# A change to a kernel

A Trainium2 kernel in raw Bass. Each change is traced through the code before it is run; then its result is given, and at the end why.

## The inputs

From the reference program:

~~~python
kernel_name = 'mk_gnn_resnorm_d2_gnn_r8_ee3a6b'
~~~

The reference program's inputs, by name, type and shape:

~~~text
x: float32 [6250, 512]
src: int32 [100000]
dst: int32 [100000]
L0_gnn_w_self: float32 [512, 512]
L0_gnn_w_neigh: float32 [512, 512]
L0_gnn_bias: float32 [512]
L0_gnn_gamma: float32 [512]
L0_gnn_beta: float32 [512]
L1_gnn_W_l: float32 [512, 512]
L1_gnn_b_l: float32 [512]
L1_gnn_W_r: float32 [512, 512]
L1_gnn_gamma: float32 [512]
L1_gnn_beta: float32 [512]
~~~

## The kernel

This version passes the check below. Lines that stand in the diff are not repeated here, as marked.

~~~python
from contextlib import ExitStack
# ... lines 2 to 7 stand in the diff
AX_X = mybir.AxisListType.X
N, E, D = 6250, 100000, 512
EPS = 1e-5
PN = 125
NT = N // PN
# ... lines 13 to 25 stand in the diff
    c = np.zeros((128, C_ALL), np.float32)
    p = np.arange(128)
    c[:, C_ID:C_ID + 128] = np.eye(128)
    c[:, C_IOTA:C_IOTA + 128] = p
    thr = np.where(p < HI, PN * p, PN * (p - HI + 1))
    c[:, C_THR:C_THR + 128] = thr
    c[:, C_TRI:C_TRI + 128] = p[None, :] < p[:, None]
    c[:, C_ONE:C_ONE + 128] = 1.0
    c[:, C_THRC] = thr
    c[:, C_BASE:C_BASE + NT] = PN * np.arange(NT)
    c[:, C_DUMP] = N + p
    c[:, C_EPS] = EPS
    return c
def wait(eng, sem, value):
    if not isinstance(value, int) or value > 0:
        eng.wait_ge(sem, value)
def hold(eng, sem, value, tick):
# ... lines 43 to 54 stand in the diff
            return ctx.enter_context(nc.sbuf_tensor(name, shape, dt))
        def pb(name, shape, dt=F32):
            return ctx.enter_context(nc.psum_tensor(name, shape, dt))
        def sem(name):
            return ctx.enter_context(nc.semaphore(name))
        cst = sb("cst", [128, C_ALL])
        w = sb("w", [128, 2, 2, KC, D])
        vec = sb("vec", [128, 6, D])
# ... lines 63 to 93 stand in the diff
        agg = sb("agg", [128, 2, D])
        aT = sb("aT", [128, 2, KC, 128])
        ext = sb("ext", [125, DX])
        cntm = sb("cntm", [128, 2])
        rcnt = sb("rcnt", [128, 2])
        rcall = sb("rcall", [128, NT])
        hb = sb("hb", [128, D])
        hn = sb("hn", [128, D])
        hg = sb("hg", [128, D])
        ha = sb("ha", [128, D])
        u = sb("u", [128, D])
        st = sb("st", [128, 2, 6])
        mv = sb("mv", [128, 2, 2])
        sd = sb("sd", [128, 3])
        rstd = sb("rstd", [128, 4])
        x1o = sb("x1o", [128, 2, D])
        hs = sb("hs", [128, D])
        h1o = sb("h1o", [128, 2, D])
        gi = sb("gi", [125, 2], I32)
        gf = sb("gf", [125, 1])
        grow = sb("grow", [125, DX])
        gold = sb("gold", [125, DX])
        same = sb("same", [125, 125])
# ... lines 117 to 123 stand in the diff
        psH = pb("psH", [128, 2, D])
        psS = pb("psS", [128, D])
        s_const, s_w, s_vec, s_dall = sem("s_const"), sem("s_w"), sem("s_vec"), sem("s_dall")
        s_pad, s_drow, s_tick, s_link = sem("s_pad"), sem("s_drow"), sem("s_tick"), sem("s_link")
        s_before, s_rowi, s_startc, s_falls, s_flagr, s_flag = [sem("s_" + n) for n in ("before", "rowi", "startc", "falls", "flagr", "flag")]
        s_pcount, s_pstart, s_pfalls, s_pflag = [sem("s_p" + n) for n in ("count", "start", "falls", "flag")]
        s_win = [sem(f"s_win{k}") for k in range(2)]
        s_idx = sem("s_idx")
# ... lines 132 to 137 stand in the diff
        s_cnt, s_rc, s_rca = sem("s_cnt"), sem("s_rc"), sem("s_rca")
        s_agg, s_at, s_aT = sem("s_agg"), sem("s_at"), sem("s_aT")
        s_ext, s_extu = sem("s_ext"), sem("s_extu")
        s_h = sem("s_h")
        s_hb, s_st, s_mv, s_rs, s_hn, s_hg, s_ha, s_u = [sem("s_" + n) for n in ("hb", "st", "mv", "rs", "hn", "hg", "ha", "u")]
        s_st2, s_mv2, s_rs2, s_x1, s_v1, s_rs3, s_hs, s_h1 = [sem("s_" + n) for n in ("st2", "mv2", "rs2", "x1", "v1", "rs3", "hs", "h1")]
        s_sd, s_sd2, s_sd3 = sem("s_sd"), sem("s_sd2"), sem("s_sd3")
        s_stx = [sem(f"s_stx{k}") for k in range(2)]
        s_sth = [sem(f"s_sth{k}") for k in range(2)]
        s_base, s_extz, s_zero, s_gi, s_gr, s_gf, s_gd, s_same, s_gs, s_gnew, s_gto, s_gout, s_gone = [
            sem("s_" + n) for n in ("base", "extz", "zero", "gi", "gr", "gf", "gd", "same", "gs", "gnew", "gto", "gout", "gone")]
        s_gstep = sem("s_gstep")
        block = ctx.enter_context(nc.Block())
        table = [x, h1]
        T = NT
        @block.sync
        def _(sp):
            sp.dma_start(cst[:, :], consts).then_inc(s_const, 16)
            sp.dma_start(dall[:, 0:ER], dst.rearrange("(p e) -> p e", p=125)).then_inc(s_dall, 16)
            sp.wait_ge(s_pad, 1)
            with nc.allow_non_contiguous_dma(reason="one column of the next row's first edges"):
                sp.dma_start(dall[0:124, ER:ER + 1],
                             dst.rearrange("(p e) -> p e", p=125)[1:125, 0:1]).then_inc(s_dall, 16)
            sp.dma_start(vec[:, :, :], vecs.rearrange("p (v d) -> p v d", v=6)).then_inc(s_vec, 16)
            sp.dma_start(w[:, :, :, :, :].rearrange("p l s c d -> p (l s c d)"), wT).then_inc(s_w, 16)
            sp.wait_ge(s_flag, 1)
            flag = sp.value_load(flagi[0:1, 0:1], min_val=0, max_val=1)
            def load_window(t, k, j):
                hold(sp, s_win[k], 32 * j, s_tick)
                at = sp.value_load(starti[0:1, bass.ds(t, 1)], min_val=0, max_val=E - CAP)
                sp.dma_start(wsrc[:, bass.ds(t * CH, CH)],
# ... lines 169 to 174 stand in the diff
                    hold(sp, s_xt, t + L * T - 1, s_tick)
                    sp.dma_start(xs[0:PN, k, :], table[L][bass.ds(t * PN, PN), :]).then_inc(s_xs[k], 16)
                    if L == 1:
# ... lines 178 to 184 stand in the diff
                        sp.dma_start(ext[:, :], sums[bass.ds(t * PN, PN), :]).then_inc(s_ext, 16)
                def store(t, k, j):
                    hold(sp, s_x1, t + L * T + 1, s_tick)
                    sp.dma_start((x1 if L == 0 else out)[bass.ds(t * PN, PN), :], x1o[0:PN, k, :]).then_inc(s_stx[k], 16)
                    if L == 0:
                        hold(sp, s_h1, t + 1, s_tick)
                        sp.dma_start(h1[bass.ds(t * PN, PN), :], h1o[0:PN, k, :]).then_inc(s_sth[k], 16)
                if L == 1:
                    for k in range(2):
                        sp.wait_ge(s_sth[k], 16 * (NT // 2))
                        sp.wait_ge(s_stx[k], 16 * (NT // 2))
                with sp.If(flag):
                    if L == 0:
                        sp.wait_ge(s_extz, 1)
                    else:
                        sp.wait_ge(s_ext, 16 * NT)
                        sp.wait_ge(s_extz, 2)
                    with sp.Fori(0, NT + 1) as i:
                        sp.dma_start(sums[bass.ds(i * PN, PN), :], ext[:, :]).then_inc(s_zero, 16)
                        hold(sp, s_zero, 16 * (i + 1 + L * (NT + 1)), s_tick)
                    with sp.Fori(0, GT) as g:
                        sp.dma_start(gi[:, 0:1], src[bass.ds(g * 125, 125)].rearrange("(p c) -> p c", c=1)).then_inc(s_gi, 16)
                        sp.dma_start(gi[:, 1:2], dst[bass.ds(g * 125, 125)].rearrange("(p c) -> p c", c=1)).then_inc(s_gi, 16)
                        hold(sp, s_gone, g + L * GT + 1, s_tick)
                tile(0, 0, 0)
                tile(1, 1, 0)
                store(0, 0, 0)
                with sp.Fori(1, NT // 2) as i:
                    tile(2 * i, 0, i)
                    store(2 * i - 1, 1, i - 1)
                    tile(2 * i + 1, 1, i)
                    store(2 * i, 0, i)
                store(NT - 1, 1, NT // 2 - 1)
            for k in range(2):
                sp.wait_ge(s_stx[k], 16 * NT)
        @block.gpsimd
        def _(pool):
            pool.memset(dall[:, ER:ER + 1], 1 << 20).then_inc(s_pad, 1)
            hold(pool, s_rowi, 1, s_tick)
            pool.indirect_dma_start(drow[:, :], None, dst.rearrange("(p e) -> p e", p=125),
                                    bass.IndirectOffsetOnAxis(ap=rowi[:, 0:1], axis=0)).then_inc(s_drow, 16)
            hold(pool, s_flag, 1, s_tick)
            flag = pool.value_load(flagi[0:1, 0:1], min_val=0, max_val=1)
            for L in range(2):
                if L == 1:
                    for k in range(2):
                        hold(pool, s_sth[k], 16 * (NT // 2), s_tick)
                with pool.If(flag):
                    hold(pool, s_zero, 16 * (NT + 1) * (L + 1), s_tick)
                    with pool.Fori(0, GT) as g:
                        n = g + L * GT
                        hold(pool, s_gi, 32 * (n + 1), s_tick)
                        pool.indirect_dma_start(grow[:, 0:D], None, table[L],
                                                bass.IndirectOffsetOnAxis(ap=gi[:, 0:1], axis=0)).then_inc(s_gr, 16)
                        pool.indirect_dma_start(gold[:, :], None, sums,
                                                bass.IndirectOffsetOnAxis(ap=gi[:, 1:2], axis=0)).then_inc(s_gr, 16)
                        hold(pool, s_gnew, n + 1, s_tick)
                        hold(pool, s_gto, n + 1, s_tick)
                        pool.indirect_dma_start(sums, bass.IndirectOffsetOnAxis(ap=gto[:, 0:1], axis=0),
                                                gold[:, :], None).then_inc(s_gout, 16)
                        hold(pool, s_gout, 16 * (n + 1), s_tick)
                        pool.sem_inc(s_gone, 1)
                def tile(t, k, j):
                    if L == 0:
                        hold(pool, s_win[k], 32 * (j + 1), s_tick)
                    hold(pool, s_desc, (t + L * T - 1) * CH, s_tick)
# ... lines 251 to 268 stand in the diff
            pe.matmul(psX[:, 0, 0:1], ones[0:1, :], flags[:, 2:3], start=True, stop=True).then_inc(s_pflag, 1)
            pe.wait_ge(s_flag, 1)
            flag = pe.value_load(flagi[0:1, 0:1], min_val=0, max_val=1)
            pe.wait_ge(s_w, 16)
            pe.wait_ge(s_base, 1)
            for L in range(2):
                with pe.If(flag):
                    with pe.Fori(0, GT) as g:
                        n = g + L * GT
                        pe.wait_ge(s_gf, n + 1)
                        pe.matmul(psS[0:125, 0:125], gf[:, 0:1].to_broadcast([125, 125]), ident[0:125, 0:125],
                                  start=True, stop=True).then_inc(s_gd, 1)
# ... lines 281 to 364 stand in the diff
            def link(ins):
                linked[0] += 1
                ins.then_inc(s_link, 1)
# ... lines 368 to 373 stand in the diff
                            ALU.is_gt).then_inc(s_before, 1)
            v.wait_ge(s_pcount, 1)
            link(v.tensor_scalar(rowf[:, :], psS[:, 0:1], 124.0, None, ALU.min))
            v.tensor_copy(rowi[:, :], rowf[:, :]).then_inc(s_rowi, 1)
            v.wait_ge(s_drow, 16)
            link(v.tensor_copy(drowf[:, :], drow[:, :]))
            link(v.tensor_scalar(drowl[:, :], drowf[:, :], cst[:, C_THRC:C_THRC + 1], None, ALU.is_lt))
            link(v.tensor_reduce(below[:, :], drowl[:, :], AX_X, ALU.add))
            v.scalar_tensor_tensor(out=startc[:, :], in0=rowf[:, :], scalar=float(ER), in1=below[:, :],
                                   op0=ALU.mult, op1=ALU.add).then_inc(s_startc, 1)
# ... lines 384 to 392 stand in the diff
            link(v.tensor_scalar(flags[:, 1:2], longest[:, :], CAP + 0.5, None, ALU.is_gt))
            v.tensor_tensor(flags[:, 2:3], flags[:, 0:1], flags[:, 1:2], ALU.max).then_inc(s_flagr, 1)
            v.wait_ge(s_flagr, 1)
# ... lines 396 to 402 stand in the diff
            v.wait_ge(s_vec, 16)
            def general(L):
                v.memset(ext[:, :], 0.0).then_inc(s_extz, 1)
                with v.Fori(0, GT) as g:
                    n = g + L * GT
                    v.wait_ge(s_gi, 32 * (n + 1))
                    v.tensor_copy(gf[:, :], gi[:, 1:2]).then_inc(s_gf, 1)
                    v.wait_ge(s_gd, n + 1)
                    v.tensor_scalar(same[:, :], psS[0:125, 0:125], gf[:, 0:1], None, ALU.is_equal).then_inc(s_same, 1)
                    v.wait_ge(s_same, n + 1)
                    v.tensor_tensor(mask[:, :], same[:, :], cst[0:125, C_TRI:C_TRI + 125], ALU.mult).then_inc(s_gstep, 1)
                    v.wait_ge(s_gstep, 5 * n + 1)
                    v.tensor_reduce(rank[:, 0:1], mask[:, :], AX_X, ALU.max).then_inc(s_gstep, 1)
                    v.tensor_tensor(rank[:, 1:2], cst[0:125, C_DUMP:C_DUMP + 1], gf[:, :], ALU.subtract).then_inc(s_gstep, 1)
                    v.wait_ge(s_gstep, 5 * n + 3)
                    v.tensor_tensor(rank[:, 2:3], rank[:, 0:1], rank[:, 1:2], ALU.mult).then_inc(s_gstep, 1)
                    v.wait_ge(s_gstep, 5 * n + 4)
                    v.tensor_tensor(gto[:, :], rank[:, 2:3], gf[:, :], ALU.add).then_inc(s_gto, 1)
# ... lines 421 to 427 stand in the diff
                with v.If(flag):
                    if L == 1:
                        v.wait_ge(s_extu, NT)
                    general(L)
                def keys(t, k, j):
                    n = t + L * T
                    if L == 0:
                        v.wait_ge(s_win[k], 32 * (j + 1))
                    wait(v, s_used, (n - 1) * CH)
                    v.tensor_tensor(key[:, k, :], wdst[:, bass.ds(t * CH, CH)],
                                    base[:, bass.ds(t, 1)].to_broadcast([128, CH]), ALU.subtract).then_inc(s_key, 1)
# ... lines 439 to 456 stand in the diff
                        v.reciprocal(rcnt[0:PN, k:k + 1], cntm[0:PN, k:k + 1]).then_inc(s_rc, 1)
# ... lines 458 to 518 stand in the diff
    import concourse.bacc as bacc
    from concourse.bass_utils import run_bass_kernel_spmd
    w = np.stack([np.asarray(a) for a in (L0_gnn_w_self, L0_gnn_w_neigh, L1_gnn_W_r, L1_gnn_W_l)])
    w = w.reshape(2, 2, D, KC, 128).transpose(4, 0, 1, 3, 2)
    vecs = np.stack([np.asarray(a) for a in (L0_gnn_bias, L0_gnn_gamma, L0_gnn_beta, L1_gnn_gamma, L1_gnn_beta,
                                             L1_gnn_b_l)])
    arrays = {
        "x": np.ascontiguousarray(x), "src": np.ascontiguousarray(src), "dst": np.ascontiguousarray(dst),
        "wT": np.ascontiguousarray(w.reshape(128, 4 * KC * D)),
        "vecs": np.ascontiguousarray(np.broadcast_to(vecs.reshape(1, 6 * D), (128, 6 * D))),
        "consts": constants(np),
    }
    nc = bacc.Bacc("TRN2", target_bir_lowering=False, num_devices=1)
    ins = [nc.dram_tensor(n, a.shape, mybir.dt.from_np(a.dtype), kind="ExternalInput").ap() for n, a in arrays.items()]
    out = nc.dram_tensor("out", (N, D), F32, kind="ExternalOutput").ap()
    h1 = nc.dram_tensor("h1", (N, D), F32, kind="Internal").ap()
    x1 = nc.dram_tensor("x1", (N, D), F32, kind="Internal").ap()
    sums = nc.dram_tensor("sums", (N + PN, DX), F32, kind="Internal").ap()
    build(nc, *ins, out, h1, x1, sums)
    r = run_bass_kernel_spmd(nc, [arrays], core_ids=[0])
    return r.results[0]["out"]
~~~

## The check

Each version is built for the chip and then run in the instruction-level simulator with its race detector on. The run must end, and the outputs must be finite and agree with the reference within bounds. A version can fail by a data race, a semaphore race, a deadlock, NaN or inf, wrong values, a read of memory that it has not written, or a refusal by the build. The simulator fills memory that was never written with NaN and refuses most reads of bytes that still belong to an earlier tile. The race detector takes semaphore waits and drains, with what follows from them, as order. Queue order serves between TensorE's matmuls and transposes, except in the row-tile case below; on another engine it does not order a compute instruction's write after an earlier compute instruction's read, whatever the distance. It also counts as data races, when nothing orders them, two engines on one PSUM bank and 32-partition quadrant, reads included; two matmuls from different row tiles of one tiling mode into one bank and quadrant; and two Pool instructions in which different Q7 cores both read or both write the same 16 partitions, the cores being counted from each operand's start partition. A wait on an engine's compute instruction covers its earlier compute instructions. Most reads of SBUF or PSUM bytes last written under another tensor's name are refused, padding included.

## Change 1, to the kernel above

~~~diff
--- before.py
+++ after.py
@@ -2,6 +2,7 @@
 import concourse.bass as bass
 from concourse import mybir
 F32 = mybir.dt.float32
+F32R = mybir.dt.float32r
 I32 = mybir.dt.int32
 ALU = mybir.AluOpType
 ACT = mybir.ActivationFunctionType
@@ -13,13 +14,17 @@
 CH = 17
 CAP = CH * 128
 KC = D // 128
+WHOLE = (3, 7, 11, 15)
+SPLIT = tuple(c for c in range(CH) if c not in WHOLE)
+NS = len(SPLIT)
+PARTS = 6
 ER = E // 125
 GT = E // 125
 HI = 64
 FAR = 1.0e6
 DX = D + 2
 C_ID, C_IOTA, C_THR, C_TRI, C_ONE = 0, 128, 256, 384, 512
-C_THRC, C_BASE, C_DUMP = 640, 641, 641 + NT
+C_THRC, C_BASE, C_DUMP = 640, 641, 643 + NT
 C_EPS = C_DUMP + 1
 C_ALL = C_EPS + 1
 def constants(np):
@@ -43,12 +48,18 @@
     wait(eng, sem, value)
     if not isinstance(value, int):
         eng.sem_inc(tick, 1)
-def over_tiles(eng, body):
-    body(0, 0, 0)
-    body(1, 1, 0)
+def over_periods(eng, period):
+    period(0, 0, 0, -1, True, False)
+    period(1, 1, 0, 0, True, True)
     with eng.Fori(1, NT // 2) as i:
-        body(2 * i, 0, i)
-        body(2 * i + 1, 1, i)
+        period(2 * i, 0, i, i - 1, True, True)
+        period(2 * i + 1, 1, i, i, True, True)
+    period(NT, 0, NT // 2, NT // 2 - 1, False, True)
+def last_in_slot(n, i):
+    if i >= PARTS:
+        return n * CH + SPLIT[i - PARTS] + 1
+    last = max(q for q in range(NS) if q % PARTS == i)
+    return (n - 1) * CH + SPLIT[last] + 1
 def build(nc, x, src, dst, wT, vecs, consts, out, h1, x1, sums):
     with ExitStack() as ctx:
         def sb(name, shape, dt=F32):
@@ -63,31 +74,34 @@
         ident = cst[:, C_ID:C_ID + 128]
         iota = cst[:, C_IOTA:C_IOTA + 128]
         ones = cst[:, C_ONE:C_ONE + 128]
+        rows = sb("rows", [128, CH, D])
+        scratch = rows[:, :, :].rearrange("p c d -> p (c d)")
         dall = sb("dall", [125, ER + 1], I32)
-        dallf = sb("dallf", [125, ER + 1])
+        dallf = scratch[0:125, 0:ER + 1]
         before = sb("before", [125, 128])
         rowf = sb("rowf", [128, 1])
         rowi = sb("rowi", [128, 1], I32)
         drow = sb("drow", [128, ER], I32)
-        drowf = sb("drowf", [128, ER])
-        drowl = sb("drowl", [128, ER])
+        drowf, drowl = scratch[:, 1024:1024 + ER], scratch[:, 2048:2048 + ER]
         below = sb("below", [128, 1])
         far = sb("far", [128, 1])
         startc = sb("startc", [128, 1])
         falls = sb("falls", [125, 1])
         startr = sb("startr", [1, NT])
-        starti = sb("starti", [1, NT], I32)
+        starti = sb("starti", [1, NT + 2], I32)
         length = sb("length", [1, NT])
         longest = sb("longest", [1, 1])
         flags = sb("flags", [1, 3])
         flagi = sb("flagi", [1, 1], I32)
-        base = sb("base", [128, NT])
-        wsrc = sb("wsrc", [128, NT * CH], I32)
-        wdst = sb("wdst", [128, NT * CH], I32)
+        base = sb("base", [128, NT + 2])
+        wsrc = sb("wsrc", [128, (NT + 2) * CH], I32)
+        wdst = sb("wdst", [128, (NT + 2) * CH], I32)
         idx = sb("idx", [128, 2, CH], I32)
         key = sb("key", [128, 2, CH])
-        hot = sb("hot", [128, 2, CH, 128])
-        rows = sb("rows", [128, CH, D])
+        hot = sb("hot", [128, 2, CH, 128], F32R)
+        high = sb("high", [128, PARTS, D], F32R)
+        low = sb("low", [128, PARTS, D], F32R)
+        ones2 = sb("ones2", [128, 2], F32R)
         xs = sb("xs", [128, 2, D])
         xr = sb("xr", [128, 2, D])
         xT = sb("xT", [128, 2, KC, 128])
@@ -117,7 +131,7 @@
         mask = sb("mask", [125, 125])
         rank = sb("rank", [125, 3])
         gto = sb("gto", [125, 1], I32)
-        psA = pb("psA", [128, D])
+        psA = pb("psA", [128, 2, D])
         psC = pb("psC", [128, 2, D // 2])
         psX = pb("psX", [128, KC, 128])
         psT = pb("psT", [128, KC, 128])
@@ -132,6 +146,7 @@
         s_desc = sem("s_desc")
         s_row = [sem(f"s_row{c}") for c in range(CH)]
         s_used = sem("s_used")
+        s_high, s_low = sem("s_high"), sem("s_low")
         s_key, s_hot = sem("s_key"), sem("s_hot")
         s_xs = [sem(f"s_xs{k}") for k in range(2)]
         s_xt, s_xT = sem("s_xt"), sem("s_xT")
@@ -169,6 +184,8 @@
                              src[bass.ds(at, CAP)].rearrange("(p c) -> p c", c=CH)).then_inc(s_win[k], 16)
                 sp.dma_start(wdst[:, bass.ds(t * CH, CH)],
                              dst[bass.ds(at, CAP)].rearrange("(p c) -> p c", c=CH)).then_inc(s_win[k], 16)
+            load_window(0, 0, 0)
+            load_window(1, 1, 0)
             for L in range(2):
                 def load_rows(t, k, j):
                     hold(sp, s_u, t + L * T - 1, s_tick)
@@ -178,7 +195,7 @@
                         sp.dma_start(xr[0:PN, k, :], x1[bass.ds(t * PN, PN), :]).then_inc(s_xs[k], 16)
                 def tile(t, k, j):
                     if L == 0:
-                        load_window(t, k, j)
+                        load_window(t + 2, k, j + 1)
                     load_rows(t, k, j)
                     with sp.If(flag):
                         hold(sp, s_extu, t + L * T, s_tick)
@@ -251,18 +268,25 @@
                     pool.tensor_copy(idx[:, k, :], wsrc[:, bass.ds(t * CH, CH)]).then_inc(s_idx, 1)
                     hold(pool, s_idx, t + L * T + 1, s_tick)
                     for c in range(CH):
-                        hold(pool, s_used, (t + L * T - 1) * CH + c + 1, s_tick)
+                        if c in SPLIT:
+                            hold(pool, s_low, (t + L * T - 1) * NS + SPLIT.index(c) + 1, s_tick)
+                        else:
+                            hold(pool, s_used, (t + L * T - 1) * CH + c + 1, s_tick)
                         pool.indirect_dma_start(rows[:, c, :], None, table[L],
                                                 bass.IndirectOffsetOnAxis(ap=idx[:, k, c:c + 1], axis=0),
                                                 engine_sem=s_desc).then_inc(s_row[c], 16)
-                over_tiles(pool, tile)
+                tile(0, 0, 0)
+                tile(1, 1, 0)
+                with pool.Fori(1, NT // 2) as i:
+                    tile(2 * i, 0, i)
+                    tile(2 * i + 1, 1, i)
         @block.tensor
         def _(pe):
             pe.wait_ge(s_const, 16)
             pe.wait_ge(s_before, 1)
             pe.matmul(psS[:, 0:1], before[:, :], ones[0:125, 0:1], start=True, stop=True).then_inc(s_pcount, 1)
             pe.wait_ge(s_startc, 1)
-            pe.matmul(psA[0:1, 0:128], startc[:, :], ident, start=True, stop=True).then_inc(s_pstart, 1)
+            pe.matmul(psA[0:1, 0, 0:128], startc[:, :], ident, start=True, stop=True).then_inc(s_pstart, 1)
             pe.wait_ge(s_falls, 1)
             pe.matmul(psT[0:1, 0, 0:1], falls[:, :], ones[0:125, 0:1], start=True, stop=True).then_inc(s_pfalls, 1)
             pe.wait_ge(s_flagr, 1)
@@ -281,84 +305,111 @@
                         pe.wait_ge(s_same, n + 1)
                         pe.wait_ge(s_gr, 32 * (n + 1))
                         pe.matmul(psX[0:125, 0, 0:2], same[:, :], grow[:, D:DX], start=True, stop=True)
-                        pe.matmul(psA[0:125, :], same[:, :], grow[:, 0:D], start=True, stop=True).then_inc(s_gs, 1)
-                def tile(t, k, j):
+                        pe.matmul(psA[0:125, 0, :], same[:, :], grow[:, 0:D], start=True, stop=True).then_inc(s_gs, 1)
+                def visit(t, k, c):
                     n = t + L * T
-                    def dense(src_sb, s, c, first, last):
-                        return pe.matmul(psH[0:PN, k, :], src_sb[:, k, c, 0:PN], w[:, L, s, c, :],
-                                         start=first, stop=last)
-                    pe.wait_ge(s_hot, n + 1)
+                    if c == 0:
+                        pe.wait_ge(s_hot, n + 1)
+                        wait(pe, s_agg, n - 1)
+                        if L == 0:
+                            wait(pe, s_cnt, n - 1)
+                    if c in SPLIT:
+                        pe.wait_ge(s_low, n * NS + SPLIT.index(c) + 1)
+                    else:
+                        pe.wait_ge(s_row[c], 16 * (n + 1))
+                    first, last = c == 0, c == CH - 1
                     if L == 0:
-                        wait(pe, s_cnt, n - 1)
+                        pe.matmul(psC[0:PN, k, 0:2], hot[:, k, c, 0:PN], ones2[:, :], start=first, stop=last)
+                    if last:
+                        with pe.If(flag):
+                            pe.wait_ge(s_ext, 16 * (n + 1))
+                            if L == 0:
+                                pe.matmul(psC[0:PN, k, 0:2], ident[0:PN, 0:PN], ext[:, D:DX],
+                                          start=False, stop=False, skip_group_check=True)
+                            pe.matmul(psA[0:PN, k, :], ident[0:PN, 0:PN], ext[:, 0:D], start=False, stop=False,
+                                      skip_group_check=True).then_inc(s_extu, 1)
+                    if c in SPLIT:
+                        b = SPLIT.index(c) % PARTS
+                        pe.matmul(psA[0:PN, k, :], hot[:, k, c, 0:PN], high[:, b, :], start=first, stop=False)
+                        pe.matmul(psA[0:PN, k, :], hot[:, k, c, 0:PN], low[:, b, :], start=False,
+                                  stop=last).then_inc(s_used, 1)
+                    else:
+                        pe.matmul(psA[0:PN, k, :], hot[:, k, c, 0:PN].bitcast(F32), rows[:, c, :], start=first,
+                                  stop=last).then_inc(s_used, 1)
+                def product(n, k, source, s, q):
+                    m = pe.matmul(psH[0:PN, k, :], source[:, k, q, 0:PN], w[:, L, s, q, :],
+                                  start=(s == 0 and q == 0), stop=(s == 1 and q == KC - 1))
+                    if s == 1 and q == KC - 1:
+                        m.then_inc(s_h, 1)
+                def dense_step(t, k, j, c):
+                    n = t + L * T
+                    if c == 0:
+                        pe.wait_ge(s_xs[k], 16 * (j + 1) if L == 0 else 16 * (NT // 2) + 32 * (j + 1))
+                        wait(pe, s_xT, n)
+                        for q in range(KC):
+                            m = pe.transpose(psX[:, q, 0:PN], xs[0:PN, k, q * 128:(q + 1) * 128], ident[0:PN, 0:PN])
+                        m.then_inc(s_xt, 1)
+                    if c == 1:
+                        pe.wait_ge(s_agg, n + 1)
+                        wait(pe, s_aT, n)
+                        for q in range(KC):
+                            m = pe.transpose(psT[:, q, 0:PN], agg[0:PN, k, q * 128:(q + 1) * 128], ident[0:PN, 0:PN])
+                        m.then_inc(s_at, 1)
+                    if 2 <= c < 2 + KC:
+                        if c == 2:
+                            pe.wait_ge(s_xT, n + 1)
+                            wait(pe, s_hb, n - 1)
+                        product(n, k, xT, 0, c - 2)
+                    if 2 + KC <= c < 2 + 2 * KC:
+                        if c == 2 + KC:
+                            pe.wait_ge(s_aT, n + 1)
+                        product(n, k, aT, 1, c - 2 - KC)
+                def period(t, k, j, jp, chunks, dense):
                     for c in range(CH):
-                        pe.wait_ge(s_row[c], 16 * (n + 1))
-                        if L == 0:
-                            pe.matmul(psC[0:PN, k, 0:1], hot[:, k, c, 0:PN], ones[:, 0:1],
-                                      start=(c == 0), stop=(c == CH - 1))
-                        if c == CH - 1:
-                            with pe.If(flag):
-                                pe.wait_ge(s_ext, 16 * (n + 1))
-                                if L == 0:
-                                    pe.matmul(psC[0:PN, k, 0:1], ident[0:PN, 0:PN], ext[:, D:D + 1],
-                                              start=False, stop=False, skip_group_check=True)
-                                pe.matmul(psA[0:PN, :], ident[0:PN, 0:PN], ext[:, 0:D], start=False, stop=False,
-                                          skip_group_check=True).then_inc(s_extu, 1)
-                        pe.matmul(psA[0:PN, :], hot[:, k, c, 0:PN], rows[:, c, :], start=(c == 0),
-                                  stop=(c == CH - 1)).then_inc(s_used, 1)
-                        if c == CH - 3:
-                            pe.wait_ge(s_xs[k], 16 * (j + 1) if L == 0 else 16 * (NT // 2) + 32 * (j + 1))
-                            wait(pe, s_xT, n)
-                            for q in range(KC):
-                                m = pe.transpose(psX[:, q, 0:PN], xs[0:PN, k, q * 128:(q + 1) * 128], ident[0:PN, 0:PN])
-                            m.then_inc(s_xt, 1)
-                    pe.wait_ge(s_xT, n + 1)
-                    wait(pe, s_hb, n - 1)
-                    dense(xT, 0, 0, True, False)
-                    dense(xT, 0, 1, False, False)
-                    pe.wait_ge(s_agg, n + 1)
-                    for q in range(KC):
-                        m = pe.transpose(psT[:, q, 0:PN], agg[0:PN, k, q * 128:(q + 1) * 128], ident[0:PN, 0:PN])
-                    m.then_inc(s_at, 1)
-                    dense(xT, 0, 2, False, False)
-                    dense(xT, 0, 3, False, False)
-                    pe.wait_ge(s_aT, n + 1)
-                    for c in range(KC):
-                        m = dense(aT, 1, c, False, c == KC - 1)
-                    m.then_inc(s_h, 1)
-                over_tiles(pe, tile)
+                        if chunks:
+                            visit(t, k, c)
+                        if dense:
+                            dense_step(t - 1, 1 - k, jp, c)
+                over_periods(pe, period)
         @block.scalar
         def _(act):
             act.wait_ge(s_const, 16)
             for L in range(2):
-                def tile(t, k, j):
-                    n = t + L * T
-                    act.wait_ge(s_xt, n + 1)
-                    act.activation(xT[:, k, :, 0:PN], psX[:, :, 0:PN], ACT.Copy).then_inc(s_xT, 1)
-                    act.wait_ge(s_used, CH * (n + 1))
-                    act.wait_ge(s_rc, n + 1)
-                    act.activation(agg[0:PN, k, :], psA[0:PN, :], ACT.Copy, scale=rcnt[0:PN, k:k + 1]).then_inc(s_agg, 1)
-                    act.wait_ge(s_at, n + 1)
-                    act.activation(aT[:, k, :, 0:PN], psT[:, :, 0:PN], ACT.Copy).then_inc(s_aT, 1)
-                def deviations(t, k, j):
+                def split(t, k, c):
+                    n, i = t + L * T, SPLIT.index(c)
+                    act.wait_ge(s_row[c], 16 * (n + 1))
+                    wait(act, s_used, last_in_slot(n, i))
+                    act.activation(high[:, i % PARTS, :], rows[:, c, :], ACT.Copy).then_inc(s_high, 1)
+                def dense_step(t, k, c):
                     n = t + L * T
                     eps = cst[0:PN, C_EPS:C_EPS + 1]
-                    if L == 0:
+                    if c == 0:
+                        act.wait_ge(s_used, CH * (n + 1))
+                        act.wait_ge(s_rc, n + 1)
+                        act.activation(agg[0:PN, k, :], psA[0:PN, k, :], ACT.Copy,
+                                       scale=rcnt[0:PN, k:k + 1]).then_inc(s_agg, 1)
+                    if c == 1:
+                        act.wait_ge(s_xt, n + 1)
+                        act.activation(xT[:, k, :, 0:PN], psX[:, :, 0:PN], ACT.Copy).then_inc(s_xT, 1)
+                    if c == 2:
+                        act.wait_ge(s_at, n + 1)
+                        act.activation(aT[:, k, :, 0:PN], psT[:, :, 0:PN], ACT.Copy).then_inc(s_aT, 1)
+                    if c == 11 and L == 0:
                         act.wait_ge(s_mv, n + 1)
                         act.activation(sd[0:PN, 0:1], mv[0:PN, 0, 1:2], ACT.Sqrt, bias=eps).then_inc(s_sd, 1)
-                    act.wait_ge(s_mv2, n + 1)
-                    act.activation(sd[0:PN, 1:2], mv[0:PN, 1, 1:2], ACT.Sqrt, bias=eps).then_inc(s_sd2, 1)
-                    if L == 0:
+                    if c == 14:
+                        act.wait_ge(s_mv2, n + 1)
+                        act.activation(sd[0:PN, 1:2], mv[0:PN, 1, 1:2], ACT.Sqrt, bias=eps).then_inc(s_sd2, 1)
+                    if c == 15 and L == 0:
                         act.wait_ge(s_v1, n + 1)
                         act.activation(sd[0:PN, 2:3], rstd[0:PN, 2:3], ACT.Sqrt, bias=eps).then_inc(s_sd3, 1)
-                tile(0, 0, 0)
-                deviations(0, 0, 0)
-                tile(1, 1, 0)
-                with act.Fori(1, NT // 2) as i:
-                    deviations(2 * i - 1, 1, i - 1)
-                    tile(2 * i, 0, i)
-                    deviations(2 * i, 0, i)
-                    tile(2 * i + 1, 1, i)
-                deviations(NT - 1, 1, NT // 2 - 1)
+                def period(t, k, j, jp, chunks, dense):
+                    for c in range(CH):
+                        if chunks and c in SPLIT:
+                            split(t, k, c)
+                        if dense:
+                            dense_step(t - 1, 1 - k, c)
+                over_periods(act, period)
         @block.vector
         def _(v):
             linked = [0]
@@ -368,6 +419,7 @@
                 v.wait_ge(s_link, linked[0])
             link(v.memset(grow[:, D:DX], 1.0))
             v.wait_ge(s_const, 16)
+            link(v.tensor_copy(ones2[:, :], ones[:, 0:2]))
             v.wait_ge(s_dall, 32)
             link(v.tensor_copy(dallf[:, :], dall[:, :]))
             v.tensor_scalar(before[:, :], cst[0:125, C_THR:C_THR + 128], dallf[:, ER - 1:ER], None,
@@ -384,9 +436,10 @@
             link(v.tensor_tensor(drowf[0:125, :], dallf[:, 0:ER], dallf[:, 1:ER + 1], ALU.is_gt))
             v.tensor_reduce(falls[:, :], drowf[0:125, :], AX_X, ALU.add).then_inc(s_falls, 1)
             v.wait_ge(s_pstart, 1)
-            link(v.tensor_scalar(startr[:, :], psA[0:1, 0:NT], float(E - CAP), None, ALU.min))
-            link(v.tensor_copy(starti[:, :], startr[:, :]))
-            link(v.tensor_tensor(length[:, :], psA[0:1, HI:HI + NT], startr[:, :], ALU.subtract))
+            link(v.tensor_scalar(startr[:, :], psA[0:1, 0, 0:NT], float(E - CAP), None, ALU.min))
+            link(v.memset(starti[:, :], 0))
+            link(v.tensor_copy(starti[:, 0:NT], startr[:, :]))
+            link(v.tensor_tensor(length[:, :], psA[0:1, 0, HI:HI + NT], startr[:, :], ALU.subtract))
             link(v.tensor_reduce(longest[:, :], length[:, :], AX_X, ALU.max))
             v.wait_ge(s_pfalls, 1)
             link(v.tensor_scalar(flags[:, 0:1], psT[0:1, 0, 0:1], 0.5, None, ALU.is_gt))
@@ -396,7 +449,7 @@
             v.tensor_copy(flagi[:, :], flags[:, 2:3]).then_inc(s_flag, 1)
             v.wait_ge(s_pflag, 1)
             link(v.tensor_scalar(far[:, :], psX[:, 0, 0:1], FAR, None, ALU.mult))
-            v.tensor_scalar(base[:, :], cst[:, C_BASE:C_BASE + NT], far[:, 0:1], None, ALU.add).then_inc(s_base, 1)
+            v.tensor_scalar(base[:, :], cst[:, C_BASE:C_BASE + NT + 2], far[:, 0:1], None, ALU.add).then_inc(s_base, 1)
             v.wait_ge(s_base, 1)
             v.wait_ge(s_flag, 1)
             flag = v.value_load(flagi[0:1, 0:1], min_val=0, max_val=1)
@@ -421,7 +474,7 @@
                     v.wait_ge(s_gs, n + 1)
                     v.tensor_tensor(gold[:, D:DX], gold[:, D:DX], psX[0:125, 0, 0:2], ALU.add).then_inc(s_gstep, 1)
                     v.wait_ge(s_gstep, 5 * n + 5)
-                    v.tensor_tensor(gold[:, 0:D], gold[:, 0:D], psA[0:125, :], ALU.add).then_inc(s_gnew, 1)
+                    v.tensor_tensor(gold[:, 0:D], gold[:, 0:D], psA[0:125, 0, :], ALU.add).then_inc(s_gnew, 1)
             for L in range(2):
                 if L == 1:
                     v.wait_ge(s_used, CH * NT)
@@ -439,18 +492,25 @@
                     v.wait_ge(s_key, n + 1)
                     v.tensor_tensor(hot[:, k, :, :], iota.unsqueeze(1).to_broadcast([128, CH, 128]),
                                     key[:, k, :].unsqueeze(2).to_broadcast([128, CH, 128]), ALU.is_equal).then_inc(s_hot, 1)
-                def normal(b, src_sb, s_in, s_stats, s_mvs, s_dev, s_out, n):
+                def moments(b, src_sb, s_in, s_stats, s_mvs, n):
                     v.wait_ge(s_in, n + 1)
                     v.bn_stats(st[0:PN, b, :], src_sb).then_inc(s_stats, 1)
                     hold(v, s_stats, n + 1, s_tick)
                     v.bn_aggr(mv[0:PN, b, :], st[0:PN, b, :]).then_inc(s_mvs, 1)
+                def inverse(b, s_dev, s_out, n):
                     v.wait_ge(s_dev, n + 1)
-                    v.reciprocal(rstd[0:PN, b:b + 1], sd[0:PN, b:b + 1]).then_inc(s_out, 1)
+                    r = (0, 1, 3)[b]
+                    v.reciprocal(rstd[0:PN, r:r + 1], sd[0:PN, b:b + 1]).then_inc(s_out, 1)
                     v.wait_ge(s_out, n + 1)
-                def tile(t, k, j):
+                def split(t, k, c):
+                    n, i = t + L * T, SPLIT.index(c)
+                    v.wait_ge(s_high, n * NS + i + 1)
+                    v.tensor_tensor(low[:, i % PARTS, :], rows[:, c, :], high[:, i % PARTS, :].bitcast(F32),
+                                    ALU.subtract).then_inc(s_low, 1)
+                def dense_step(t, k, j, c):
                     n = t + L * T
-                    x_k = xs[0:PN, k, :]
-                    if L == 0:
+                    mv0, mv1 = mv[0:PN, 0, :], mv[0:PN, 1, :]
+                    if c == 0 and L == 0:
                         v.wait_ge(s_used, CH * (n + 1))
                         v.tensor_scalar(cntm[0:PN, k:k + 1], psC[0:PN, k, 0:1], 1.0, None, ALU.max).then_inc(s_cnt, 1)
                         v.wait_ge(s_cnt, n + 1)
@@ -458,61 +518,71 @@
                         v.wait_ge(s_rc, n + 1)
                         v.tensor_scalar(rcall[0:PN, bass.ds(t, 1)], rcnt[0:PN, k:k + 1], 1.0, None,
                                         ALU.mult).then_inc(s_rca, 1)
-                    else:
+                    if c == 0 and L == 1:
                         v.wait_ge(s_rca, NT)
                         v.wait_ge(s_agg, n - 1)
                         v.tensor_scalar(rcnt[0:PN, k:k + 1], rcall[0:PN, bass.ds(t, 1)], 1.0, None,
                                         ALU.mult).then_inc(s_rc, 1)
-                    mv0, mv1 = mv[0:PN, 0, :], mv[0:PN, 1, :]
+                    if c == 9:
+                        v.wait_ge(s_h, n + 1)
+                        wait(v, s_hn if L == 0 else s_ha, n)
+                        v.tensor_tensor(hb[0:PN, :], psH[0:PN, k, :], vec[0:PN, 0 if L == 0 else 5, :],
+                                        ALU.add).then_inc(s_hb, 1)
                     if L == 0:
-                        v.wait_ge(s_h, n + 1)
-                        wait(v, s_hn, n)
-                        v.tensor_tensor(hb[0:PN, :], psH[0:PN, k, :], vec[0:PN, 0, :], ALU.add).then_inc(s_hb, 1)
-                        normal(0, hb[0:PN, :], s_hb, s_st, s_mv, s_sd, s_rs, n)
-                        v.tensor_scalar(hn[0:PN, :], hb[0:PN, :], mv0[:, 0:1], rstd[0:PN, 0:1],
-                                        ALU.subtract, ALU.mult).then_inc(s_hn, 1)
-                        v.wait_ge(s_hn, n + 1)
-                        v.tensor_tensor(hg[0:PN, :], hn[0:PN, :], vec[0:PN, 1, :], ALU.mult).then_inc(s_hg, 1)
-                        v.wait_ge(s_hg, n + 1)
-                        v.tensor_tensor(ha[0:PN, :], hg[0:PN, :], vec[0:PN, 2, :], ALU.add).then_inc(s_ha, 1)
-                        v.wait_ge(s_ha, n + 1)
-                        v.scalar_tensor_tensor(out=u[0:PN, :], in0=ha[0:PN, :], scalar=0.0, in1=x_k,
-                                               op0=ALU.max, op1=ALU.add).then_inc(s_u, 1)
+                        if c == 9:
+                            moments(0, hb[0:PN, :], s_hb, s_st, s_mv, n)
+                        if c == 11:
+                            inverse(0, s_sd, s_rs, n)
+                            v.tensor_scalar(hn[0:PN, :], hb[0:PN, :], mv0[:, 0:1], rstd[0:PN, 0:1],
+                                            ALU.subtract, ALU.mult).then_inc(s_hn, 1)
+                            v.wait_ge(s_hn, n + 1)
+                            v.tensor_tensor(hg[0:PN, :], hn[0:PN, :], vec[0:PN, 1, :], ALU.mult).then_inc(s_hg, 1)
+                        if c == 12:
+                            v.wait_ge(s_hg, n + 1)
+                            v.tensor_tensor(ha[0:PN, :], hg[0:PN, :], vec[0:PN, 2, :], ALU.add).then_inc(s_ha, 1)
+                            v.wait_ge(s_ha, n + 1)
+                            v.scalar_tensor_tensor(out=u[0:PN, :], in0=ha[0:PN, :], scalar=0.0, in1=xs[0:PN, k, :],
+                                                   op0=ALU.max, op1=ALU.add).then_inc(s_u, 1)
                     else:
-                        v.wait_ge(s_h, n + 1)
-                        v.wait_ge(s_ha, n)
-                        v.tensor_tensor(hb[0:PN, :], psH[0:PN, k, :], vec[0:PN, 5, :], ALU.add).then_inc(s_hb, 1)
-                        v.wait_ge(s_hb, n + 1)
-                        v.wait_ge(s_xs[k], 16 * (NT // 2) + 32 * (j + 1))
-                        v.scalar_tensor_tensor(out=ha[0:PN, :], in0=hb[0:PN, :], scalar=0.0, in1=xr[0:PN, k, :],
-                                               op0=ALU.max, op1=ALU.add).then_inc(s_ha, 1)
-                        v.wait_ge(s_ha, n + 1)
-                        v.tensor_tensor(u[0:PN, :], ha[0:PN, :], xr[0:PN, k, :], ALU.add).then_inc(s_u, 1)
-                    normal(1, u[0:PN, :], s_u, s_st2, s_mv2, s_sd2, s_rs2, n)
-                    wait(v, s_stx[k], 16 * (j + L * (NT // 2)))
-                    v.tensor_scalar(x1o[0:PN, k, :], u[0:PN, :], mv1[:, 0:1], rstd[0:PN, 1:2],
-                                    ALU.subtract, ALU.mult).then_inc(s_x1, 1)
-                    if L == 0:
-                        v.tensor_scalar(rstd[0:PN, 2:3], mv1[:, 1:2], rstd[0:PN, 1:2], rstd[0:PN, 1:2],
-                                        ALU.mult, ALU.mult).then_inc(s_v1, 1)
-                        v.wait_ge(s_sd3, n + 1)
-                        v.reciprocal(rstd[0:PN, 3:4], sd[0:PN, 2:3]).then_inc(s_rs3, 1)
-                        v.wait_ge(s_rs3, n + 1)
+                        if c == 11:
+                            v.wait_ge(s_hb, n + 1)
+                            v.wait_ge(s_xs[k], 16 * (NT // 2) + 32 * (j + 1))
+                            v.scalar_tensor_tensor(out=ha[0:PN, :], in0=hb[0:PN, :], scalar=0.0, in1=xr[0:PN, k, :],
+                                                   op0=ALU.max, op1=ALU.add).then_inc(s_ha, 1)
+                        if c == 12:
+                            v.wait_ge(s_ha, n + 1)
+                            v.tensor_tensor(u[0:PN, :], ha[0:PN, :], xr[0:PN, k, :], ALU.add).then_inc(s_u, 1)
+                    if c == 13:
+                        moments(1, u[0:PN, :], s_u, s_st2, s_mv2, n)
+                    if c == 14:
+                        inverse(1, s_sd2, s_rs2, n)
+                        if L == 0:
+                            v.tensor_scalar(rstd[0:PN, 2:3], mv1[:, 1:2], rstd[0:PN, 1:2], rstd[0:PN, 1:2],
+                                            ALU.mult, ALU.mult).then_inc(s_v1, 1)
+                        wait(v, s_stx[k], 16 * (j + L * (NT // 2)))
+                        v.tensor_scalar(x1o[0:PN, k, :], u[0:PN, :], mv1[:, 0:1], rstd[0:PN, 1:2],
+                                        ALU.subtract, ALU.mult).then_inc(s_x1, 1)
+                    if c == 16 and L == 0:
                         v.wait_ge(s_x1, n + 1)
+                        inverse(2, s_sd3, s_rs3, n)
                         v.scalar_tensor_tensor(out=hs[0:PN, :], in0=x1o[0:PN, k, :], scalar=rstd[0:PN, 3:4],
                                                in1=vec[0:PN, 3, :], op0=ALU.mult, op1=ALU.mult).then_inc(s_hs, 1)
                         v.wait_ge(s_hs, n + 1)
                         wait(v, s_sth[k], 16 * j)
                         v.tensor_tensor(h1o[0:PN, k, :], hs[0:PN, :], vec[0:PN, 4, :], ALU.add).then_inc(s_h1, 1)
-                keys(0, 0, 0)
-                keys(1, 1, 0)
-                tile(0, 0, 0)
-                with v.Fori(1, NT // 2) as i:
-                    keys(2 * i, 0, i)
-                    tile(2 * i - 1, 1, i - 1)
-                    keys(2 * i + 1, 1, i)
-                    tile(2 * i, 0, i)
-                tile(NT - 1, 1, NT // 2 - 1)
+                def period(t, k, j, jp, chunks, dense):
+                    for c in range(CH):
+                        if dense and c == 0:
+                            dense_step(t - 1, 1 - k, jp, 0)
+                        if chunks and c in SPLIT:
+                            split(t, k, c)
+                        if chunks and c == 5:
+                            keys(t + 1, 1 - k, j + k)
+                        if dense and c > 0:
+                            dense_step(t - 1, 1 - k, jp, c)
+                if L == 0:
+                    keys(0, 0, 0)
+                over_periods(v, period)
 def kernel(x, src, dst, L0_gnn_w_self, L0_gnn_w_neigh, L0_gnn_bias, L0_gnn_gamma, L0_gnn_beta,
            L1_gnn_W_l, L1_gnn_b_l, L1_gnn_W_r, L1_gnn_gamma, L1_gnn_beta):
     import numpy as np
~~~

### Trace

1. The hunks, in order.
- `F32R` is added.
- `WHOLE`, `SPLIT` (13 chunks), `NS = 13`, `PARTS = 6`; `C_DUMP` moves to `643 + NT`.
- `over_periods` replaces `over_tiles`; `last_in_slot` is new.
- `dallf`, `drowf`, `drowl` become views of `rows`; `starti`, `base`, `wsrc`, `wdst` grow by two tiles; `hot` becomes F32R; `high`, `low`, `ones2` are new.
- `psA` becomes `[128, 2, D]`.
- `s_high`, `s_low` are new.
- SP loads windows 0 and 1 first, then window `t + 2` per tile.
- Pool guards the gather into `rows[:, c, :]` with `s_low` or `s_used`.
- PE: `visit`, `product`, `dense_step`, `period`.
- ACT: `split`, `dense_step`.
- DVE: `ones2`, `starti`, `base`, `psA` indices, `moments`, `inverse`, `split`, `dense_step`; `keys(t + 1, ...)` moves to chunk 5, and `keys(0, 0, 0)` runs only for `L == 0`.

2. Space. PSUM: `psA` 2 banks, `psC` 1, `psX` 1, `psT` 1, `psH` 2, `psS` 1, total 8 of 8. SBUF per partition in bytes: `cst` 2780, `w` 32768, `vec` 12288, `rows` 34816, `dall` 3204, `drow` 3200, `wsrc` and `wdst` 7072, `hot` 17408, `high` and `low` 24576, six 4096-byte buffers (`xs`, `xr`, `xT`, `agg`, `aT`, `x1o`) and `h1o` 28672, six 2048-byte buffers 12288, `ext`, `grow`, `gold` 6168, small tiles about 3000. That is about 188,000 bytes, under the roughly 208 KiB usable.

3. Constants. `C_BASE` = 641, and `c[:, C_BASE:C_BASE + NT]` fills 641..690. Columns 691 and 692 stay at the zero from `np.zeros`, and `C_DUMP` = 693. So `base[:, 50]` is `far`, the same value as `base[:, 0]`. `starti` is zeroed under `link`, and `starti[0, 0]` is 0 when the threshold is 0, so window 50 repeats window 0.

4. The scratch views. `dallf` covers columns 0..800, `drowf` 1024..1823, `drowl` 2048..2847, all in `rows` and disjoint. The last DVE reads precede the `s_flag` increment, and Pool holds on `s_flag` before any gather. The name stays `rows`.

5. Counts on `s_win[k]`. SP posts 32 before the loops and 32 per tile of layer 0, 26 windows per slot. `load_window(t + 2, k, j + 1)` holds for `32 * (j + 1)` first, so one window per semaphore is in flight. `keys(t + 1, 1 - k, j + k)` at t = 49 has j = 24, k = 1: `keys(50, 0, 25)` waits for 32·26 = 832, which window 50 reaches.

6. The layer hand-over of keys. `keys(50)` in layer 0 has n = 50, writes slot 0 and is the 51st increment of `s_hot`; PE `visit` at t = 0, L = 1 waits for 51. Step 3 gives it tile 0's data. In layer 1 `keys(1)` has n = 51, consistent with the count. Is `hot[:, k]` overwritten early? `wait(v, s_used, (n - 1) * CH)` covers all visits of tile n − 2, the slot's last reader.

7. Slots of `high` and `low`. Index i maps to b = i % 6: slot 0 serves i = 0, 6, 12, slot 1 serves 1, 7. For i = 0, `last` = 12 and the wait is (n − 1)·17 + 17; for i = 6 it is n·17 + 1. These name the `s_used` increment on the `low` matmul of the slot's previous user. That matmul waited on `s_low`, so the DVE read of `high` is covered too, and DVE's write of `low` follows through `s_high`. Pool's `s_low` hold covers both the ACT and DVE reads of `rows[:, c, :]`.

8. Deadlock between the three streams, period t.
- ACT chunk 0 needs `s_rc` t, which DVE posts first in its period after `s_used` 17t.
- ACT's `aT` copy stands after split 2 and needs PE's `dense_step` 1, which follows visit 1 and needs only `s_low` of chunk 1.
- DVE chunk 9 needs `s_h`, posted at PE chunk 9 after visit 9; DVE's split 9 precedes it. ACT split 9 (i = 7) needs visit 1.
- ACT chunk 11 needs `s_mv` from DVE chunk 9; DVE chunk 11 needs `s_sd`. ACT has done split 10 by then.
- Chunks 14, 15, 16 chain `s_mv2`, `s_sd2`, `s_v1`, `s_sd3` forwards.
- SP loads `xs` for tile n after `s_u` n − 1, posted in period n − 1; PE needs it in period n + 1.
No cycle appears.

9. `psA`, `psX`, `psT`, `psH`. Visit 0 of tile n waits on `s_agg` n − 1, the ACT read of tile n − 2 from the same bank. `psX` is guarded by `wait(pe, s_xT, n)`, `psT` by `wait(pe, s_aT, n)`, `psH` by `wait(pe, s_hb, n - 1)`. Each closes its bank.

10. `psC`. Its shape is `[128, 2, D // 2]` fp32: 2·256·4 = 2048 bytes, one bank for both k. PE writes `psC[0:PN, k, 0:2]` at every chunk of layer 0, partitions 0..124. DVE reads `psC[0:PN, k, 0:1]` for tile n after `v.wait_ge(s_used, CH * (n + 1))`. Is PE's write for tile n + 1 ordered after that read? In the old code PE passed `pe.wait_ge(s_agg, n + 1)` inside tile n, which follows `s_rc` and so the DVE read, before tile n + 1 began. In the new order visit 0 of tile n + 1 comes first, with these waits:
- `s_hot` n + 2: `keys(n + 1)` ran at chunk 5 of period n, before the read.
- `wait(pe, s_agg, n - 1)` and `wait(pe, s_cnt, n - 1)`, with n + 1 in place of n: value n, which covers tile n − 1 only.
- `pe.wait_ge(s_low, n * NS + SPLIT.index(c) + 1)`: chunk 0 is in `SPLIT`, so PE waits for DVE's split 0 of tile n + 1.
DVE's `period` runs `if dense and c == 0: dense_step(...)` before `split`. With real numbers, period 1: DVE reads `psC[:, 0]`, posts `s_cnt` 1, waits on it, then split posts `s_low` 14; PE waits for 14 before its first `psC[:, 1]` write. The bank is ordered in that direction. In the other direction, the read waits on `s_used` for the last visit, issued after the last `psC` matmul, and the Trainium skill, PSUM page, states that matmuls complete in program order. `start=True` clears only bits, after the read.

11. DVE neighbours. `hb` is rewritten after `s_hn` or `s_ha`. `rstd[:, 2:3]` is read by ACT before `s_sd3`, which DVE waits on at chunk 16. ACT's `sd` writes follow `s_mv`, `s_mv2`, `s_v1` of the next tile, each after the `s_out` wait on the reciprocal. `mv1` is read at chunk 14 and rewritten a period later, after waits on later DVE instructions. In layer 1 `rcnt` is rewritten after `s_agg` n − 1. `key[:, k]` is rewritten after `s_used`, which follows `s_hot`.

12. Operands. F32R matmuls pair `hot` with `high`, `low`, `ones2`, each written under its own name first, with even free sizes 2 and 512 and 125 output partitions from partition 0. `hot` holds 0 and 1, and `high + low` restores the row up to the rounding of `low`. Groups mix F32R and F32 matmuls; the Trainium skill does not say whether the build restricts that or a 125-column F32R weight, so this remains an open risk. The remaining Pool and window lines are left out.

13. No race, cycle or count mismatch follows from the printed lines. The riskiest new access is PE's write into the shared `psC` bank, closed by the `s_low` wait at chunk 0 together with DVE's `dense_step` 0 standing before `split`. A pass is expected, with a build refusal of the F32R operands as the next most likely outcome.

Verdict before the run: it passes the check (chance of passing: 62 in 100).

### Result

The version failed with a semaphore race.

~~~text
SemaphoreRace: The program ends on core 0 but no engine of the core is ordered after these semaphore increments. Wait for each on core 0 before the program ends (a plain Pool drain also waits for Pool's own DMAs):
  semaphore $119 s_win1: SP (I-282) (incremented it to 816), SP (I-285) (incremented it to 832)
~~~

## Trying a fix

The message names two SP increments of `s_win1`, to 816 and to 832, that nothing is ordered after. `load_window(1, 1, 0)` raises that semaphore to 32, and `load_window(t + 2, k, j + 1)` adds 32 for each of 25 odd tiles of layer 0, so 32 · 26 = 832. The last pair is window 51, issued at t = 49, where the preceding `hold` asks only for 800. Pool's `tile` stops at 32 · 25 = 800 on slot 1, and `keys(50, 0, 25)` waits for 832 on slot 0 alone. Step 5 checked only that slot. The changed `load_window` call set the fault off. A repair must wait for slot 1's 832. SP's closing loop does so without delaying any tile.

~~~diff
--- before.py
+++ after.py
@@ -235,4 +235,5 @@
             for k in range(2):
                 sp.wait_ge(s_stx[k], 16 * NT)
+                sp.wait_ge(s_win[k], 32 * (NT // 2 + 1))
         @block.gpsimd
         def _(pool):
~~~

Each slot of `s_win` receives exactly 832, so the added waits are met and count every increment, 816 included. They are constant and stand after the last store, so they can hold back no tile and add no cycle. No space is used. The remaining risk is a fault that the end-of-program message hid, above all wrong values from the rounded F32R split; the message names no other semaphore, which favours a pass. Chance of passing: 88 in 100.

The patched version passed the check.

The run confirms that SP's closing waits cure the fault; the patched version was not run on a chip. The wait on `s_win[0]` repeats what `keys(50, 0, 25)` already asks, so only slot 1 needed it. "A repair must wait for slot 1's 832" is too strong: leaving out the load of window 51 would also remove the unwaited increments. The patch keeps that unused load and gives up nothing of the change.

## Why change 1 failed

The message gives the deciding rule: before the program ends, some engine must be ordered after each increment it lists. Before the change every window belonged to a real tile, so Pool and `keys` waited for each load.

No printed line reads window 51, so it does not feed the outputs. The Trainium skill, DMA page, says HWDGE completion is not FIFO per issuing engine. Harm on a chip is unsettled and not run.

The trace in hindsight. Step 5 stopped short, though its counts hold. It asked whether each wait can be met, not whether each increment is waited for: "`keys(50, 0, 25)` waits for 32·26 = 832, which window 50 reaches" settles slot 0 and leaves slot 1's last 32 unmatched.

The sign in the printed code is the distance: SP prefetches two tiles ahead (`t + 2`), while `keys` runs one ahead (`t + 1`). Listing the highest wait on each slot in SP, Pool and DVE would have shown it.

Step 13's "No race, cycle or count mismatch follows from the printed lines" is therefore false. The build refusal of F32R operands, feared in steps 12 and 13, did not occur, and the patched version passed with those operands unchanged.

Two smaller statements are also too wide, with no effect on the result. Step 4's "before any gather" does not hold for every gather: Pool's gather into `drow` stands before that hold and does not touch the scratch views. Step 8's "needs only `s_low` of chunk 1" fits visit 1 alone: PE's `dense_step` 1 also waits on `s_agg` and `s_aT`, which ACT posts before the `aT` copy in question, so no cycle follows.

To carry over. When a change moves a DMA prefetch further ahead than its consumers run, compare each slot semaphore's final count with the highest value any engine waits for, slot by slot. Some engine must be ordered after every DMA's completion increment before the program ends, so a load issued past the last tile needs a wait that covers it (for Pool's own DMAs a plain Pool drain serves too), or must be left out.
